# A change to a kernel

A Trainium2 kernel in raw Bass. Each change is traced through the code before it is run; then its result is given, and at the end why.

## The inputs

From the reference program:

~~~python
kernel_name = 'mk_cond_resid_d4_seqx_r4_10edf6'
~~~

The reference program's inputs, by name, type and shape:

~~~text
x: float32 [32, 64, 512]
itok_Bx257_0_4111: int32 [32, 257]
itok_B_37_3939: int32 [32]
itok_B_0_7: int32 [32]
itok_B_0_3: int32 [32]
itok_B_0_6: int32 [32]
L0_cond_Wq: float32 [512, 512]
L0_cond_Wk: float32 [256, 512]
L0_cond_Wv: float32 [256, 512]
L0_cond_Wo: float32 [512, 512]
L0_cond_q_norm_scale: float32 [64]
L0_cond_k_norm_scale: float32 [64]
L0_cond_k_blocks: float32 [4112, 4, 16, 64]
L0_cond_v_blocks: float32 [4112, 4, 16, 64]
L1_cond_weights: float32 [8, 64, 64]
L2_cond_W_base: float32 [512, 512]
L2_cond_Wt: float32 [512, 512]
L2_cond_A: float32 [4, 16, 512]
L2_cond_B_w: float32 [4, 512, 16]
L2_cond_Wp: float32 [512, 512]
L2_cond_scaling: float32 [4]
L3_cond_W: float32 [512, 512]
L3_cond_A: float32 [8, 16, 512]
L3_cond_Bm: float32 [8, 512, 16]
L3_cond_scalings: float32 [8]
~~~

## The kernel

This version passes the check below. Parts that the changes do not touch are left out, as marked.

~~~python
import concourse.bass as bass
from concourse import mybir
from contextlib import ExitStack
import numpy as np
NB, NT, D = 32, 64, 512
G, HD = 4, 64
BLOCK, WINDOW, NSLOT = 16, 256, 257
NPOOL = 16 * NSLOT
TILES = NB // 2
C = D // 128
WS = 21
NW = 5
WK = WS * BLOCK
CH = 3
KP = WK // CH
PAIRS = 2 * KP // BLOCK
SINGLES = KP // BLOCK
PAIR_W = 8 * (PAIRS - 1) + KP
SINGLE_W = 16 * (SINGLES - 1) + KP
NE2, NE3, RANK = 4, 8, 16
STAGES = 3
RING = 8
NONE = 4096
NEG = 1.0e30
_WIDTHS = [[("inv", 32), ("tpos", 1), ("wpos", 1), ("win", 1), ("toff", NW * BLOCK), ("code", 1)],
# ... lines 26 to 28 left out
CONST, NCONST = {}, [0, 0, 0]
# ... lines 30 to 35 left out
    def put(name, a):
        k, c, w = CONST[name]
        t[k][:a.shape[0], c:c + w] = a.reshape(a.shape[0], w)
# ... lines 39 to 66 left out
class Tile:
    def __init__(self, j, c, size=4):
        self.j, self.c, self.size = j, c, size
    def n(self, per, plus):
        return self.j * (self.size * per) + (per * self.c + plus)
    def part(self, u):
        return 2 * self.c + u
    def b(self, u, per, plus):
        return self.j * (2 * self.size * per) + (per * self.part(u) + plus)
    def ring(self, u, pieces):
        q, r = divmod(self.part(u), RING)
        return r, self.j * (16 * pieces) + 16 * pieces * (q + 1)
def after(eng, sem, value):
    if not isinstance(value, int) or value > 0:
        eng.wait_ge(sem, value)
def build(nc, xt, xtok, kvrows, wkv, wq, wo, qs, ks, w1, wb, wt, a2t, b2t, wpt, s2, w3, a3t, b3t, s3,
          table, kvl, picks, const, constf, constl, out):
    f32, i32, f16, f32r = mybir.dt.float32, mybir.dt.int32, mybir.dt.float16, mybir.dt.float32r
    ALU, ACT, AX = mybir.AluOpType, mybir.ActivationFunctionType, mybir.AxisListType.X
    ctx = ExitStack()
    with ctx:
        def sb(name, shape, dt=f32):
            return ctx.enter_context(nc.sbuf_tensor(name, shape, dt))
        def sem(name):
            return ctx.enter_context(nc.semaphore(name))
        newkv = nc.dram_tensor("newkv", [NB * NT, 2 * G * HD], f32).ap()
        newkv_t = newkv.rearrange("(n p) f -> n p f", p=128)
        cst = [sb("cst", [128, NCONST[0]]), sb("cst_few", [NB, NCONST[1]]), sb("cst_late", [128, NCONST[2]])]
        def con(name, rows=128):
            k, c, w = CONST[name]
            return cst[k][0:rows, c:c + w]
        ident = con("ident")
        w1_tab = nc.dram_tensor("w1_tab", [8, 64, 64], f32).ap()
        down2_tab = nc.dram_tensor("down2_tab", [NE2, 128, C, RANK], f32).ap()
        down3_tab = nc.dram_tensor("down3_tab", [NE3, 128, C, RANK], f32).ap()
        up2_tab = nc.dram_tensor("up2_tab", [NE3 * NE2 * RANK, 512], f32).ap()
        up3_tab = nc.dram_tensor("up3_tab", [NE3 * RANK, 512], f32).ap()
        wide = sb("wide", [128, 2, C, 512])
        wt_s, wpt_s = wide[:, 0], wide[:, 1]
# ... lines 106 to 136 left out
        xt_s = [sb("xt_s0", [128, C, 128])]
# ... lines 138 to 147 left out
        w1i = [sb(f"w1i{i}", [128, 128]) for i in range(2)]
        m23_s = [sb(f"m23_{w}", [128, C, 512], f32r) for w in ("hi", "lo")]
        wq_s = [sb(f"wq_{w}", [128, C, 512], f32r) for w in ("hi", "lo")]
        xq_s = [sb(f"xq_{w}", [128, C, 128], f32r) for w in ("hi", "lo")]
        wo_s = [sb(f"wo_{w}", [128, C, 512], f32r) for w in ("hi", "lo")]
        qt_s = sb("qt_s", [128, 512])
        early_ctx = ctx.enter_context(ExitStack())
        def early(name, shape, dt=f32):
            return early_ctx.enter_context(nc.sbuf_tensor(name, shape, dt))
        wkv_s = early("wkv_s", [128, C, 512])
        kvo = [early(f"kvo{i}", [128, 512]) for i in range(4)]
        costab["k"], sintab["k"] = early("kcos", [128, TILES, 64]), early("ksin", [128, TILES, 64])
        xq_first = early("xq_first", [128, C, 128])
        xt_s += [early(f"xt_s{i}", [128, C, 128]) for i in range(1, 4)]
        stage = [early(f"stage{i}", [128, 512]) for i in range(STAGES)]
        w1_s = early("w1_s", [64, 8, 64])
        setup_ctx = ctx.enter_context(ExitStack())
        def setup(name, shape, dt=f32):
            return setup_ctx.enter_context(nc.sbuf_tensor(name, shape, dt))
        ang = setup("ang", [128, TILES, 32])
# ... lines 168 to 178 left out
        setup_ctx.close()
        wb_s = early("wb_s", [128, C, 512])
        w3_s = early("w3_s", [128, C, 512])
        b3_s = early("b3_s", [128, 512])
        a3_s = early("a3_s", [128, C, 128])
        down2_s = early("down2_s", [128, NE2, C, RANK])
        down3_s = early("down3_s", [128, NE3, C, RANK])
        up2t_s = early("up2t_s", [128, C, 2, 64])
        up2_s = early("up2_s", [128, 512])
        cross = early("cross", [128, 64])
        cross_s = early("cross_s", [128, NE3, 64])
        a2_s = early("a2_s", [128, C, 64])
        b2_s = early("b2_s", [128, C, 64])
        early_ctx.close()
        windows_more = sb("windows_more", [128, 4 * CH * 512])
        kv_s = [w[0:KP, CH * 512 * i:CH * 512 * (i + 1)].rearrange("p (c n) -> p c n", c=CH)
                for w in (windows, windows_more) for i in range(4)]
        up_s = [sb(f"up_s{i}", [128, 512]) for i in range(NE3 // 2)]
        kt_s = [sb(f"kt_s{p}", [128, WK]) for p in range(2)]
        mask = [sb(f"mask{i}", [128, WK]) for i in range(2)]
        xtok_s = sb("xtok_s", [128, 512])
        down_sel = [sb(f"down_sel{i}", [128, C, 64]) for i in range(2)]
        pt_s = [sb(f"pt_s{i}", [KP, CH, 128]) for i in range(G)]
        up_sel = [sb(f"up_sel{i}", [128, 512]) for i in range(2)]
        ot_s = [sb(f"ot_{w}", [128, 4, 128], f32r) for w in ("hi", "lo")]
        x1 = sb("x1", [128, 512])
        x2t = sb("x2t", [128, C, 128])
        x2s = [sb(f"x2_{w}", [128, C, 128], f32r) for w in ("hi", "lo")]
        zm = sb("zm", [128, 128])
        xo = sb("xo", [128, 512])
        gb = [ctx.enter_context(nc.psum_tensor(f"gb{i}", [128, 512], f32)) for i in range(2)]
        sbk = [ctx.enter_context(nc.psum_tensor(f"sbk{i}", [128, 512], f32)) for i in range(2)]
        tb = [ctx.enter_context(nc.psum_tensor(f"tb{i}", [128, 512], f32)) for i in range(2)]
        ob = [ctx.enter_context(nc.psum_tensor(f"ob{i}", [128, 512], f32)) for i in range(2)]
        names = """l_const l_few l_late l_table l_kvc l_kv l_scale l_wt l_wpt l_wb l_w3 l_ab3 l_w1 l_scl l_picks
            set_dve blk_ready zeroed tab_ready sin_done slot_ready scale_ready qtab_ready
            blkd_ready blkrow_mm blkrow_ev covered same_ready rows0_ready rows1_ready later_ready lose_mm wcode_ready win_mm rows_ready
            idx_mm idx_ready down2_mm down2_ev down3_mm down3_ev up2t_mm up2t_ev up2_mm up2_ev cross_mm cross_ev cross_ready
            wb_ident w3_ident w1_ident m23_mm m23_hi m23_lo b3_scaled up_mm up_ev up_stored tabs_stored split_hi split_lo
            ka_mm k_sq k_copied k_ss k_ms k_rstd k_t2 k_n k_rot
            wo_begun q_mm q_sq q_ss q_ms q_rstd q_n q_t2 q_rot qt_mm qt_ready l_xq xq_hi xq_lo
            kt_mm kt_ev s_mm mask_band mask_ready negs_ready exp_done rinv_ready prob_ready
            pt_mm pt_ev pv_mm ot_hi ot_lo idx_copied
            wo_mm x1_ready l_xtok l1_mm x2_hi x2_lo x2_ready z_mm z_ready out_mm xo_ready stored""".split()
        S = {n: sem(n) for n in names}
        l_wkv = [sem(f"l_wkv{i}") for i in range(C)]
        l_stage = [sem(f"l_stage{i}") for i in range(STAGES)]
        l_xt = [sem(f"l_xt{i}") for i in range(4)]
        kv_stored = [sem(f"kv_stored{i}") for i in range(4)]
        kv_old = [sem(f"kv_old{i}") for i in range(RING)]
# ... lines 229 to 231 left out
        def wait_alone(eng, *waits):
            waits = [(sem, v if isinstance(v, int) else eng.snap(eng.to_reg(v)))
                     for sem, v in waits if not isinstance(v, int) or v > 0]
            if waits:
                eng.wait_ge(S["l_const"], 16)
                for sem, v in waits:
                    eng.wait_ge(sem, v)
        splits = [(w[0][:, c], w[1][:, c], src[:, c]) for w, src in ((wq_s, wq), (wo_s, wo)) for c in range(C)]
        HALF_A = TILES // 2
        def angle_table(eng, w, n):
            a, b = n // 2, n % 2
            tab, wave = ((costab, cosx), (costab, cosx), (sintab, nsinx), (sintab, sinx))[n]
            scale = nscale[w][:, 32 * (a ^ b):32 * (a ^ b) + 32].unsqueeze(1).to_broadcast([128, TILES, 32])
            return eng.tensor_tensor(tab[w][:, :, 32 * b:32 * b + 32], wave[:], scale, ALU.mult)
        @block.sync
        def _(sp):
            def load_xt(n, i):
                sp.dma_start(xt_s[i][:], xt[n]).then_inc(l_xt[i], 16)
            load_xt(0, 0)
            for c in range(C):
                sp.dma_start(wkv_s[:, c], wkv[:, c]).then_inc(l_wkv[c], 16)
            load_xt(1, 1)
            sp.wait_ge(l_wkv[2], 16)
            for i in range(2, 4):
                load_xt(i, i)
            for w, src in (("q", qs), ("k", ks)):
                sp.dma_start(nscale[w][:], src.partition_broadcast(128)).then_inc(S["l_scale"], 16)
            def store_kv(n):
                sp.wait_ge(S["k_rot"], n + 1)
                sp.dma_start(newkv_t[n], kvo[n % 4][:]).then_inc(kv_stored[n % 4], 16)
            pieces = [(w1_s[:], w1.rearrange("s a b -> a s b"), "l_w1")]
            pieces += [(wt_s[:, c], wt[:, c], "l_wt") for c in range(C)] + [(a2_s[:], a2t, "l_wt")]
            pieces += [(wpt_s[:, c], wpt[:, c], "l_wpt") for c in range(C)] + [(b2_s[:], b2t, "l_wpt")]
            late_pieces = [(w[:, c], src[:, c], name) for c in range(C) for w, src, name in ((wb_s, wb, "l_wb"), (w3_s, w3, "l_w3"))]
            late_pieces += [(a3_s[:], a3t, "l_ab3"), (b3_s[:], b3t, "l_ab3")]
            for n in range(TILES):
                if n < TILES - 4:
                    sp.wait_ge(S["ka_mm"], n + 1)
                    load_xt(n + 4, n % 4)
                if n >= 2:
                    store_kv(n - 2)
                if n == 0:
                    sp.dma_start(xq_first[:], xt[0]).then_inc(S["l_xq"], 16)
                if n == TILES - 3:
                    sp.wait_ge(S["ka_mm"], TILES - 3)
                    sp.dma_start(xt_s[0][:], xt[1]).then_inc(S["l_xq"], 16)
                i = n if n < STAGES else n - 4 if n - 4 >= STAGES else len(splits)
                if i < len(splits):
                    if i >= STAGES:
                        sp.wait_ge(S["split_lo"], i - STAGES + 1)
                    sp.dma_start(stage[i % STAGES][:], splits[i][2]).then_inc(l_stage[i % STAGES], 16)
                if n == HALF_A:
                    sp.wait_ge(S["qtab_ready"], 1)
                    sp.wait_ge(S["rows_ready"], 1)
                    sp.wait_ge(S["rows0_ready"], 1)
                    sp.wait_ge(S["later_ready"], 1)
                for dst, src, name in pieces[max(n - 1, 0):n] + late_pieces[2 * max(n - HALF_A, 0):2 * max(n - HALF_A + 1, 0)]:
                    sp.dma_start(dst, src).then_inc(S[name], 16)
            store_kv(TILES - 2)
# ... lines 291 to 297 left out
            def store_up_tables():
                for e in range(NE3 // 2):
                    sp.wait_ge(S["up_ev"], e + 1)
                    sp.dma_start(up2_tab[128 * e:128 * e + 128], up_s[e][:]).then_inc(S["up_stored"], 16)
                sp.wait_ge(S["up_stored"], 16 * NE3 // 2)
            def load_xq(n, before):
                after(sp, S["xq_lo"], before)
                sp.dma_start(xt_s[0][:], xt[n]).then_inc(S["l_xq"], 16)
            def load_picked(t, layer=True, up=True):
                i = t.c % 2
# ... lines 308 to 320 left out
            def store_out(n, ready):
                sp.wait_ge(S["xo_ready"], ready)
                sp.dma_start(out[n], xo[:]).then_inc(S["stored"], 16)
# ... lines 324 to 355 left out
        def _(pool):
# ... lines 357 to 360 left out
            def root(w, h, value):
                pool.wait_ge(S[w + "_ms"], value)
                nc.gpsimd.tensor_tensor(nr[w]["rstd"][:], nr[w]["ms"][:], half[:, 0:h], ALU.pow).then_inc(S[w + "_rstd"], 1)
            P = nc.gpsimd
# ... lines 365 to 373 left out
            def add_identity(w, loaded, done):
                pool.wait_ge(S[loaded[0]], loaded[1])
                for c in range(C):
                    d = w[:, c, 128 * c:128 * c + 128]
                    last = P.tensor_tensor(d, d, ident, ALU.add)
                last.then_inc(S[done], 1)
# ... lines 380 to 408 left out
            def copy_index(t, u, k):
                i = (t.part(u) + k) % RING
                n = t.b(u, 1, k)
                src = idx_all[:, n:n + 1, :] if isinstance(n, int) else idx_all[:, bass.ds(n, 1), :]
                nc.gpsimd.tensor_copy(idx_b[i][:], src.rearrange("p a k -> p (a k)")).then_inc(S["idx_copied"], 1)
            kvpairs = kvrows.rearrange("(n a) f -> n (a f)", a=2)
            def gather_pair(t, u, k):
                r, done = t.ring(u + k, 2)
                nc.gpsimd.indirect_dma_start(
                    kv_s[r][:, 0:2, :].rearrange("p a f -> p (a f)"), None, kvpairs,
                    bass.IndirectOffsetOnAxis(ap=idx_b[r][:, 0:1], axis=0),
                    bounds_check=NPOOL * BLOCK // 2 - 1, oob_is_err=False).then_inc(kv_old[r], 16)
            def gather_single(t, u, k):
                r, done = t.ring(u + k, 2)
                nc.gpsimd.indirect_dma_start(
                    kv_s[r][:, 2, :], None, kvrows, bass.IndirectOffsetOnAxis(ap=idx_b[r][:, CH:CH + 1], axis=0),
                    bounds_check=NPOOL * BLOCK - 1, oob_is_err=False).then_inc(kv_old[r], 16)
            def gather_new(t, u, k):
                r, done = t.ring(u + k, CH)
                for c in range(CH):
                    nc.gpsimd.indirect_dma_start(
                        kv_s[r][:, c, :], None, newkv, bass.IndirectOffsetOnAxis(ap=idx_b[r][:, (1, 2, 4)[c]:(1, 2, 4)[c] + 1], axis=0),
                        bounds_check=NB * NT - 1, oob_is_err=False).then_inc(kv_new[r], 16)
# ... lines 432 to 457 left out
            def lay_over(t, u, k):
                r, done = t.ring(u + k, 2)
                wait_alone(pool, (kv_old[r], done))
                gather_new(t, u, k)
# ... lines 462 to 501 left out
        def _(act):
# ... lines 503 to 506 left out
            act.dma_start(cst[1][:], constf).then_inc(S["l_few"], 16)
            for d, s in ((scl2[0:64], s2), (scl2[64:128], s2), (scl3[:], s3)):
                act.dma_start(d, s).then_inc(S["l_scl"], 16)
            act.dma_start(picks_s[:], picks).then_inc(S["l_picks"], 16)
            def key_copy(n):
                i = n % 4
                act.wait_ge(S["ka_mm"], n + 1)
                after(act, kv_stored[i], 16 * (n // 4))
                nc.scalar.activation(kvo[i][:], gb[n % 2][:], ACT.Copy).then_inc(S["k_copied"], 1)
            def key_square(n):
                after(act, S["k_ss"], n - 1)
                act.wait_ge(S["k_copied"], n + 1)
                nc.scalar.activation(nr["k"]["sq"][n % 2][:], kvo[n % 4][:, 0:256].rearrange("p (g d) -> p g d", g=G),
                                     ACT.Square).then_inc(S["k_sq"], 1)
            key_copy(0)
            key_copy(1)
            act.wait_ge(S["tab_ready"], 1)
            nc.scalar.activation(sinx[:], rest[:], ACT.Sin)
            nc.scalar.activation(nsinx[:], rest[:], ACT.Sin, scale=-1.0)
            nc.scalar.activation(cosx[:], turns[:], ACT.Sin).then_inc(S["sin_done"], 1)
            def square(n, bank):
                act.wait_ge(S["q_mm"], n)
                nc.scalar.activation(nr["q"]["sq"][0][:], bank[:].rearrange("p (h d) -> p h d", h=8),
                                     ACT.Square).then_inc(S["q_sq"], 1)
            def queries(n, used, bank):
                act.wait_ge(S["qt_mm"], n)
                after(act, S["s_mm"], used)
                nc.scalar.activation(qt_s[:], bank[:], ACT.Copy).then_inc(S["qt_ready"], 1)
            HW = WS * NB // 2
            def evac(dst, src, ready, done):
                act.wait_ge(S[ready], 1)
                nc.scalar.activation(dst, src, ACT.Copy).then_inc(S[done], 1)
            brow = blkrow[:].rearrange("p s b -> p (s b)")
            def split_high(i):
                act.wait_ge(l_stage[i % STAGES], 16 * (i // STAGES + 1))
                nc.scalar.activation(splits[i][0], stage[i % STAGES][:], ACT.Copy).then_inc(S["split_hi"], 1)
            def xq_high(count, src, ready):
                act.wait_ge(S["l_xq"], 16 * count if isinstance(count, int) else ready)
                after(act, S["q_mm"], count - 1)
                nc.scalar.activation(xq_s[0][:], src[:], ACT.Copy).then_inc(S["xq_hi"], 1)
            def m23_high(c, bank):
                act.wait_ge(S["m23_mm"], c + 1)
                nc.scalar.activation(m23_s[0][:, c], bank[:], ACT.Copy).then_inc(S["m23_hi"], 1)
            for i in range(2):
                evac(brow[:, HW * i:HW * i + HW], ob[i][0:NB, 0:HW], "blkrow_mm", "blkrow_ev")
            key_square(0)
            key_square(1)
            for n in range(2, TILES):
                key_copy(n)
                key_square(n)
                if n == 3:
                    xq_high(1, xq_first, 16)
                if 5 <= n < 5 + len(splits):
                    split_high(n - 5)
                if n == 11:
                    evac(idx_all[:], tb[0][0:KP, 0:(2 + CH) * NB].rearrange("p (k b) -> p b k", b=NB), "idx_mm", "idx_ready")
                    square(1, sbk[0])
                if n == 13:
                    evac(down2_s[:].rearrange("p e c r -> p c e r"),
                         ob[0][:, 0:256].rearrange("p (c e r) -> p c e r", c=C, e=NE2), "down2_mm", "down2_ev")
                    queries(1, 0, sbk[1])
                if n == 14:
                    evac(up2t_s[:], ob[1][:, 0:256].rearrange("p (c r) -> p c r", c=C).unsqueeze(2).to_broadcast([128, C, 2, 64]),
                         "up2t_mm", "up2t_ev")
            xq_high(2, xt_s[0], 32)
            for c in range(C):
                m23_high(c, (tb[0], tb[1], ob[0], ob[1])[c])
            def keys(t, u, k, parts=range(2)):
                for p in parts:
                    act.wait_ge(S["kt_mm"], t.b(u, 2, 2 * k + p + 1))
                    after(act, S["s_mm"], t.b(u, 4, 4 * (k - 1) + 2 * p + 2))
                    nc.scalar.activation(kt_s[p][:], tb[p][:, 0:WK], ACT.Copy).then_inc(S["kt_ev"], 1)
            def exps(t, u, k, g):
                i = (t.part(u) + k) % 2
                act.wait_ge(S["negs_ready"], t.b(u, 4, 4 * k + g + 1))
                after(act, S["pt_mm"], t.b(u, 4, 4 * (k - 2) + g + 1))
                nc.scalar.activation(prob[i][:, g, :], neg_s[:, g, :], ACT.Exp, bias=negmax[:, g:g + 1], scale=-1.0,
                                     accum_out=psum_p[i][:, g:g + 1]).then_inc(S["exp_done"], 1)
            def probs_t(t, u, g):
                act.wait_ge(S["pt_mm"], t.b(u, 4, g + 1))
                after(act, S["pv_mm"], t.b(u, 2, g // 2 - 1))
                nc.scalar.activation(pt_s[g][:], tb[g % 2][0:KP, 0:CH * 128].rearrange("p (c q) -> p c q", c=CH),
                                     ACT.Copy).then_inc(S["pt_ev"], 1)
            def attn_out(t, u):
                act.wait_ge(S["pv_mm"], t.b(u, 2, 2))
                after(act, S["wo_mm"], t.n(1, 0))
                nc.scalar.activation(ot_s[0][:, :, 64 * u:64 * u + 64],
                                     ob[u][:, 0:256].rearrange("p (k t) -> p k t", k=4), ACT.Copy).then_inc(S["ot_hi"], 1)
            def copy_bank(src, dst, ready, value, done):
                act.wait_ge(S[ready], value)
                nc.scalar.activation(dst, src, ACT.Copy).then_inc(S[done], 1)
            def layer1(t):
                copy_bank(gb[1][:].rearrange("p (c t) -> p c t", c=C), x2t[:], "l1_mm", t.n(1, 0), "x2_ready")
            def layer1_high(t):
                copy_bank(x2t[:], x2s[0][:], "x2_ready", t.n(1, 0), "x2_hi")
            def layer3(t):
                act.wait_ge(S["out_mm"], t.n(1, 0))
                act.wait_ge(S["stored"], t.n(16, 0))
                nc.scalar.activation(xo[:], gb[0][:], ACT.Copy).then_inc(S["xo_ready"], 1)
            def tile(t, first, last, more):
                if not first:
# ... lines 608 to 613 left out
                if first:
                    act.wait_ge(S["up2_mm"], 1)
                    act.wait_ge(S["l_scl"], 48)
                    nc.scalar.activation(up2_s[:], gb[1][:], ACT.Copy, scale=scl2[:]).then_inc(S["up2_ev"], 1)
                exps(t, 0, 1, 0)
                probs_t(t, 0, 2)
# ... lines 620 to 668 left out
        def _(dve):
            n_set = [0]
            def link(ins):
                n_set[0] += 1
                ins.then_inc(S["set_dve"], 1)
                dve.wait_ge(S["set_dve"], n_set[0])
            V = nc.vector
# ... lines 676 to 697 left out
            MAGIC = 1.5 * 2.0 ** 23
# ... lines 699 to 717 left out
            def norm_rotate(w, h, src, dst, tab, value, sq, gate=None, before=None, midway=None, between=None):
                def done(step):
                    return S[w + "_" + step]
                k = nr[w]
                dve.wait_ge(done("sq"), value)
                V.reduce_sum(k["ss"][:], k["sq"][sq][:], AX).then_inc(done("ss"), 1)
                dve.wait_ge(done("ss"), value)
                V.tensor_scalar(k["ms"][:], k["ss"][:], 1.0 / HD, 1e-6, ALU.mult, ALU.add).then_inc(done("ms"), 1)
                cos, sin = (x[w][:, tab:tab + 1, :] if isinstance(tab, int) else x[w][:, bass.ds(tab, 1), :] for x in (costab, sintab))
                if w == "k":
                    dve.wait_ge(S["k_copied"], value)
                if before:
                    before()
                V.tensor_tensor(k["t1"][:], src, cos.to_broadcast([128, h, 64]), ALU.mult)
                V.tensor_tensor(k["t2"][:, :, 0:32], src[:, :, 32:64], sin[:, :, 0:32].to_broadcast([128, h, 32]), ALU.mult)
                V.tensor_tensor(k["t2"][:, :, 32:64], src[:, :, 0:32], sin[:, :, 32:64].to_broadcast([128, h, 32]),
                                ALU.mult).then_inc(done("t2"), 1)
                if midway:
                    midway()
                dve.wait_ge(done("t2"), value)
                V.tensor_tensor(k["t1"][:], k["t1"][:], k["t2"][:], ALU.add).then_inc(done("n"), 1)
                if between:
                    between()
                if gate:
                    gate()
                dve.wait_ge(done("rstd"), value)
                dve.wait_ge(done("n"), value)
                V.tensor_tensor(dst, k["t1"][:], k["rstd"][:].unsqueeze(2).to_broadcast([128, h, 64]),
                                ALU.mult).then_inc(done("rot"), 1)
            def key_tile(n):
                k = kvo[n % 4][:, 0:256].rearrange("p (g d) -> p g d", g=G)
                norm_rotate("k", 4, k, k, n, n + 1, n % 2)
            def split_low(i):
                hi, lo, _ = splits[i]
                dve.wait_ge(S["split_hi"], i + 1)
                V.tensor_tensor(lo, stage[i % STAGES][:], hi.bitcast(f32), ALU.subtract).then_inc(S["split_lo"], 1)
            def split_xq(count, src):
                dve.wait_ge(S["xq_hi"], count)
                V.tensor_tensor(xq_s[1][:], src[:], xq_s[0][:].bitcast(f32), ALU.subtract).then_inc(S["xq_lo"], 1)
            def query_tile(t, plus, before, midway, between, bank):
                norm_rotate("q", 8, bank[:].rearrange("p (h d) -> p h d", h=8), qrot[:].rearrange("p (h d) -> p h d", h=8),
                            t.n(1, plus), t.n(1, plus + 1), 0, before=before, midway=midway, between=between,
                            gate=lambda: after(dve, S["qt_mm"], t.n(1, plus)))
            dve.wait_ge(S["blkrow_ev"], 2)
            brow = blkrow[:].rearrange("p s b -> p (s b)")
# ... lines 763 to 766 left out
            dve.wait_ge(S["same_ready"], 1)
            dve.wait_ge(S["l_few"], 16)
            V.tensor_tensor(later[:], same[:, :, (WS - NW) * NB:], con("order", NB).rearrange("p (j e) -> p j e", j=NW),
                            ALU.mult).then_inc(S["later_ready"], 1)
            key_tile(1)
            key_tile(2)
            dve.wait_ge(S["lose_mm"], 1)
            V.scalar_tensor_tensor(wcode[:], tb[0][0:NB, 0:NW * BLOCK], 0.0, code[:], ALU.is_equal, ALU.mult).then_inc(S["wcode_ready"], 1)
            key_tile(3)
            HW = WS * NB // 2
            dve.wait_ge(S["win_mm"], 1)
            for i in range(2):
                w = ob[i][0:BLOCK, 0:HW]
                link(V.tensor_scalar(none[:, HW * i:HW * i + HW], w, 0.0, float(NONE), ALU.is_equal, ALU.mult))
                last = V.scalar_tensor_tensor(fresh_rows[:, HW * i:HW * i + HW], w, -1.0, none[:, HW * i:HW * i + HW], ALU.add, ALU.add)
            last.then_inc(S["rows_ready"], 1)
            key_tile(4)
            split_xq(1, xq_first)
            for n in range(5, 12):
                key_tile(n)
                if n - 5 < len(splits):
                    split_low(n - 5)
            dve.wait_ge(S["qtab_ready"], 1)
            query_tile(Tile(0, 0), 0, None, None, None, sbk[0])
            for n in range(12, TILES):
                key_tile(n)
                if n - 5 < len(splits):
                    split_low(n - 5)
            link(V.tensor_scalar(start[:], k0f[:], -16.0, con("wpos"), ALU.mult, ALU.add))
            link(V.scalar_tensor_tensor(start[:], r0f[:], 1.0, start[:], ALU.add, ALU.max))
            V.scalar_tensor_tensor(band[:], r0f[:], float(WINDOW), start[:], ALU.add, ALU.add)
            link(V.tensor_scalar(start[:], start[:], -1.0, 0.25, ALU.mult, ALU.add))
            link(V.scalar_tensor_tensor(limit[:], r0f[:], WINDOW + 0.25, start[:], ALU.add, ALU.mult))
            def m23_low(c, bank):
                dve.wait_ge(S["m23_hi"], c + 1)
                V.tensor_tensor(m23_s[1][:, c], bank[:], m23_s[0][:, c].bitcast(f32), ALU.subtract).then_inc(S["m23_lo"], 1)
            split_xq(2, xt_s[0])
            for c in range(C):
                m23_low(c, (tb[0], tb[1], ob[0], ob[1])[c])
            def make_mask(t, u, k):
                m = mask[(t.part(u) + k) % 2]
                n = t.b(u, 1, k)
                col = (lambda a: a[:, n:n + 1]) if isinstance(n, int) else (lambda a: a[:, bass.ds(n, 1)])
                V.scalar_tensor_tensor(m[:], con("diff"), col(band), con("diff"), ALU.subtract, ALU.mult).then_inc(S["mask_band"], 1)
                dve.wait_ge(S["mask_band"], t.b(u, 1, k + 1))
                V.tensor_scalar(m[:], m[:], col(limit), -NEG, ALU.is_gt, ALU.mult).then_inc(S["mask_ready"], 1)
            def scores(t, u, k, heads=range(G)):
                dve.wait_ge(S["mask_ready"], t.b(u, 1, k + 1))
                for g in heads:
                    wait_alone(dve, (S["s_mm"], t.b(u, 4, 4 * k + g + 1)),
                               (S["exp_done"], t.b(u, 4, 4 * (k - 1) + g + 1)))
                    V.tensor_tensor_reduce(out=neg_s[:, g, :], in0=sbk[g % 2][:, 0:WK], in1=mask[(t.part(u) + k) % 2][:],
                                           scale=-1.0 / 16, scalar=3.0e38, op0=ALU.add, op1=ALU.min,
                                           accum_out=negmax[:, g:g + 1]).then_inc(S["negs_ready"], 1)
            def inverse(t, u, k, p):
                i = (t.part(u) + k) % 2
                dve.wait_ge(S["exp_done"], t.b(u, 4, 4 * k + 2 * p + 2))
                V.reciprocal(rinv[i][:, 2 * p:2 * p + 2], psum_p[i][:, 2 * p:2 * p + 2]).then_inc(S["rinv_ready"], 1)
            def norm(t, u, k, heads):
                i = (t.part(u) + k) % 2
                dve.wait_ge(S["rinv_ready"], t.b(u, 2, 2 * k + heads[0] // 2 + 1))
                for g in heads:
                    V.tensor_scalar(prob[i][:, g, :], prob[i][:, g, :], rinv[i][:, g:g + 1], None, ALU.mult).then_inc(S["prob_ready"], 1)
            def attn_residual(t):
                dve.wait_ge(S["wo_mm"], t.n(1, 0))
                dve.wait_ge(S["l_xtok"], t.n(16, 0))
                V.tensor_tensor(x1[:], gb[1][:], xtok_s[:], ALU.add).then_inc(S["x1_ready"], 1)
            def split_x2(t):
                dve.wait_ge(S["x2_hi"], t.n(1, 0))
                V.tensor_tensor(x2s[1][:], x2t[:], x2s[0][:].bitcast(f32), ALU.subtract).then_inc(S["x2_lo"], 1)
            def split_attn(t, u):
                dve.wait_ge(S["ot_hi"], t.b(u, 1, 1))
                V.tensor_tensor(ot_s[1][:, :, 64 * u:64 * u + 64], ob[u][:, 0:256].rearrange("p (k t) -> p k t", k=4),
                                ot_s[0][:, :, 64 * u:64 * u + 64].bitcast(f32), ALU.subtract).then_inc(S["ot_lo"], 1)
            def own_ranks(t):
                dve.wait_ge(S["z_mm"], t.n(1, 0))
                V.tensor_tensor(zm[:], ob[1][:, 0:128], con("same_u"), ALU.mult).then_inc(S["z_ready"], 1)
# ... lines 844 to 853 left out
                def before():
                    scores(t, 0, 1, (0, 1))
                def midway():
                    inverse(t, 0, 1, 0)
                    norm(t, 0, 1, (0, 1))
                def between():
                    if first:
                        carry(0)
                        carry(1)
# ... lines 863 to 887 left out
            def carry(e):
                dve.wait_ge(S["up2_ev"], 1)
                dve.wait_ge(S["up_mm"], e + 1)
                V.scalar_tensor_tensor(up_s[e][:], (gb[1], ob[1], gb[0], ob[1])[e][:], scl2[:], up2_s[:],
                                       ALU.mult, ALU.add).then_inc(S["up_ev"], 1)
# ... lines 893 to 909 left out
        def _(pe):
            mm = nc.tensor.matmul
            def dense(bank, lhs, rhs, more=None):
                for c in range(C):
                    last = mm(bank, lhs(c), rhs(c), start=(c == 0), stop=(c == C - 1 and more is None))
                return last
            def dense3(bank, lhs, rhs, low, more=False, begun=None):
                for c in range(C):
                    for b in range(2):
                        last = mm(bank, lhs(0, c), rhs(b, c), start=(c == 0 and b == 0), stop=False)
                        if begun and c == 0 and b == 0:
                            last.then_inc(begun, 1)
                pe.wait_ge(*low)
                for c in range(C):
                    last = mm(bank, lhs(1, c), rhs(0, c), start=False, stop=(c == C - 1 and not more))
                return last
            INDEX_PART = 2
            def lay_index(part):
                if part == 0:
                    pe.wait_ge(S["rows0_ready"], 1)
                    pe.wait_ge(S["rows1_ready"], 1)
                for n in range(INDEX_PART * part, min(INDEX_PART * (part + 1), WS)):
                    if n < PAIRS:
                        begin = 8 * (PAIRS - 1 - n)
                        last = mm(tb[0][0:KP, 0:CH * NB], con("pair", BLOCK)[:, begin:begin + KP],
                                  pair_rows[:, n].rearrange("p k b -> p (k b)"), start=(n == 0), stop=(n == PAIRS - 1))
                    else:
                        begin = 16 * (WS - 1 - n)
                        last = mm(tb[0][0:KP, CH * NB:(CH + 2) * NB], con("single", BLOCK)[:, begin:begin + KP],
                                  single_rows[:, n - PAIRS].rearrange("p k b -> p (k b)"), start=(n == PAIRS), stop=(n == WS - 1))
                    if n == WS - 1:
                        last.then_inc(S["idx_mm"], 1)
            def key_tile(n, index_from=None):
                r = n % 4
                pe.wait_ge(l_xt[r], 16 * (n // 4) + 16)
                after(pe, S["k_copied"], n - 1)
                for c in range(C):
                    last = mm(gb[n % 2][:], xt_s[r][:, c, :], wkv_s[:, c, :], start=(c == 0), stop=(c == C - 1))
                    if c == C - 1:
                        last.then_inc(S["ka_mm"], 1)
                    if index_from is not None:
                        lay_index(index_from + c)
            def queries(count, bank):
                pe.wait_ge(S["xq_hi"], count)
                dense3(bank[:], lambda p, c: xq_s[p][:, c, :], lambda p, c: wq_s[p][:, c, :],
                       (S["xq_lo"], count)).then_inc(S["q_mm"], 1)
            def queries_t(n, bank):
                pe.wait_ge(S["q_rot"], n)
                o = bank[:].rearrange("p (a v q t) -> p a q v t", a=2, v=2, q=2)
                for k in range(4):
                    last = nc.tensor.transpose(o[:, k // 2, k % 2], qrot[:, 128 * k:128 * k + 128], ident)
                last.then_inc(S["qt_mm"], 1)
            pe.wait_ge(l_xt[0], 16)
            for c in range(C):
                pe.wait_ge(l_wkv[c], 16)
                last = mm(gb[0][:], xt_s[0][:, c, :], wkv_s[:, c, :], start=(c == 0), stop=(c == C - 1))
            last.then_inc(S["ka_mm"], 1)
            key_tile(1)
            HW = WS * NB // 2
# ... lines 969 to 998 left out
            def narrow(bank, width, lhs, rhs, ks=range(C)):
                for k in ks:
                    for c in range(C):
                        last = mm(bank[:, width * k:width * k + width], lhs(c, k), rhs(c), start=(c == 0), stop=(c == C - 1))
                return last
# ... lines 1004 to 1008 left out
            key_tile(14)
            pe.wait_ge(S["l_wpt"], 16 * (C + 1))
            narrow(ob[1], 64, lambda c, k: wpt_s[:, c, 128 * k:128 * k + 128], lambda c: b2_s[:, c, :]).then_inc(S["up2t_mm"], 1)
            key_tile(15)
            pe.wait_ge(S["wb_ident"], 1)
# ... lines 1014 to 1036 left out
            def keys_t(t, u, k):
                r, done = t.ring(u + k, CH)
                pe.wait_ge(kv_new[r], done)
                for p in range(2):
                    after(pe, S["pt_ev"], t.b(u, 4, 4 * (k - 2) + 3 + p))
                    for c in range(CH):
                        last = nc.tensor.transpose(tb[p][:, KP * c:KP * c + KP], kv_s[r][:, c, 128 * p:128 * p + 128],
                                                   ident[0:KP, 0:KP])
                    last.then_inc(S["kt_mm"], 1)
            def scores(t, u, k, heads):
                if (t.part(u) + k) % 2 == 0 and heads[0] == 0:
                    pe.wait_ge(S["qt_ready"], t.n(1, (u + k) // 2 + 1))
                for g in heads:
                    p, h = g // 2, g % 2
                    if h == 0:
                        pe.wait_ge(S["kt_ev"], t.b(u, 2, 2 * k + p + 1))
                    after(pe, S["negs_ready"], t.b(u, 4, 4 * k + g - 1))
                    v = (u + k) % 2
                    half_rows = slice(64 * h, 64 * h + 64)
                    mm(sbk[h][:, 0:WK], qt_s[half_rows, 256 * p + 128 * v:256 * p + 128 * v + 128], kt_s[p][half_rows, :],
                       start=True, stop=True).then_inc(S["s_mm"], 1)
            def probs_t(t, u, g, last_batch):
                i = t.part(u) % 2
                if g >= 2:
                    pe.wait_ge(S["pt_ev"], t.b(u, 4, g - 1))
                elif last_batch:
                    pe.wait_ge(S["pt_ev"], t.b(u, 4, g - 1))
                else:
                    pe.wait_ge(S["kt_ev"], t.b(u, 2, 2 + g + 1))
                pe.wait_ge(S["prob_ready"], t.b(u, 4, g + 1))
                for c in range(CH):
                    last = nc.tensor.transpose(tb[g % 2][0:KP, 128 * c:128 * c + 128], prob[i][:, g, KP * c:KP * c + KP], ident)
                last.then_inc(S["pt_mm"], 1)
            def values(t, u, p):
                r, _ = t.ring(u, CH)
                pe.wait_ge(S["pt_ev"], t.b(u, 4, 2 * p + 2))
                after(pe, S["ot_lo"], t.b(u, 1, -1))
                for c in range(CH):
                    for h in range(2):
                        g = 2 * p + h
                        last = mm(ob[u][64 * h:64 * h + 64, 128 * p:128 * p + 128], kv_s[r][:, c, 256 + 64 * g:320 + 64 * g],
                                  pt_s[g][:, c, :], start=(c == 0), stop=(c == CH - 1))
                last.then_inc(S["pv_mm"], 1)
            def project(t, more=True):
                pe.wait_ge(S["qt_ready"], t.n(1, 1) if more else TILES)
                pe.wait_ge(S["ot_hi"], t.b(0, 1, 0))
                dense3(gb[1][:], lambda p, c: ot_s[p][:, c, :], lambda p, c: wo_s[p][:, c, :],
                       (S["ot_lo"], t.b(0, 1, 0)), begun=S["wo_begun"]).then_inc(S["wo_mm"], 1)
            def picked(t, w, each):
                count = (each * (t.n(1, -1) // 2 + 1) if isinstance(t.j, int)
                         else t.j * (t.size // 2 * each) + each * ((t.c - 1) // 2 + 1))
                pe.wait_ge(l_pick[w][(t.c + 1) % 2], count)
            def layer1(t):
                pe.wait_ge(S["x1_ready"], t.n(1, 0))
                picked(t, "w1", 32)
                for c in range(C):
                    last = mm(gb[1][:, 128 * c:128 * c + 128], x1[:, 128 * c:128 * c + 128], w1i[(t.c + 1) % 2][:], start=True, stop=True)
                last.then_inc(S["l1_mm"], 1)
            def ranks(t):
                pe.wait_ge(S["x2_ready"], t.n(1, 0))
                picked(t, "down", 64)
                for c in range(C // 2):
                    for h in range(2):
                        k = C // 2 * h + c
                        last = mm(ob[1][64 * h:64 * h + 64, 0:128], down_sel[(t.c + 1) % 2][:, k], x2t[:, k, :],
                                  start=(c == 0), stop=(c == C // 2 - 1))
                last.then_inc(S["z_mm"], 1)
            def layer3(t, queries_in_bank):
                if queries_in_bank:
                    pe.wait_ge(S["q_t2"], t.n(1, 2))
                pe.wait_ge(S["x2_hi"], t.n(1, 0))
                dense3(gb[0][:], lambda p, c: x2s[p][:, c, :], lambda p, c: m23_s[p][:, c, :],
                       (S["x2_lo"], t.n(1, 0)), more=True)
            def layer3_ranks(t):
                pe.wait_ge(S["z_ready"], t.n(1, 0))
                picked(t, "up", 128)
                mm(gb[0][:], zm[:], up_sel[(t.c + 1) % 2][:], start=False, stop=True).then_inc(S["out_mm"], 1)
            def tile(t, first, last):
                if not first:
# ... lines 1116 to 1164 left out
            keys_t(t0, 0, 0)
            pe.wait_ge(S["k_copied"], TILES - 1)
            pe.wait_ge(S["l_ab3"], 32)
            narrow(gb[0], 128, lambda c, k: wb_s[:, c, 128 * k:128 * k + 128], lambda c: a3_s[:, c, :], range(2))
# ... lines 1169 to 1171 left out
            scores(t0, 0, 0, (2, 3))
            pe.wait_ge(S["k_copied"], TILES)
            dense(gb[1][:], lambda c: up2t_s[:, c, :, :].rearrange("p a r -> p (a r)"),
                  lambda c: w3_s[:, c, :]).then_inc(S["up2_mm"], 1)
# ... lines 1176 to 1192 left out
def kernel(x, itok_Bx257_0_4111, itok_B_37_3939, itok_B_0_7, itok_B_0_3, itok_B_0_6,
# ... lines 1194 to 1198 left out
    def chunks(a):
        a = np.asarray(a)
        return np.ascontiguousarray(a.reshape(-1, 128, a.shape[1]).transpose(1, 0, 2))
# ... lines 1202 to 1219 left out
        b2t=chunks(np.asarray(L2_cond_B_w).transpose(1, 0, 2).reshape(D, NE2 * RANK)),
        wpt=chunks(np.asarray(L2_cond_Wp).T),
# ... lines 1222 to 1233 left out
    args = {n: nc.dram_tensor(n + "_dram", a.shape, mybir.dt.from_np(a.dtype), kind="ExternalInput").ap()
            for n, a in arrays.items()}
    out = nc.dram_tensor("out_dram", (TILES, 128, D), mybir.dt.float32, kind="ExternalOutput").ap()
# ... lines 1237 to 1240 left out
~~~

## The check

Each version is built for the chip and then run in the instruction-level simulator with its race detector on. The run must end, and the outputs must be finite and agree with the reference within bounds. A version can fail by a data race, a semaphore race, a deadlock, NaN or inf, wrong values, a read of memory that it has not written, or a refusal by the build. The simulator fills memory that was never written with NaN and refuses most reads of bytes that still belong to an earlier tile.

## Change 1, to the kernel above

~~~diff
--- before.py
+++ after.py
@@ -188,7 +188,8 @@
         cross = early("cross", [128, 64])
         cross_s = early("cross_s", [128, NE3, 64])
         a2_s = early("a2_s", [128, C, 64])
-        b2_s = early("b2_s", [128, C, 64])
+        b2_s = xq_first[:].rearrange("p c n -> p (c n)")[:, 0:C * 64].rearrange("p (c r) -> p c r", c=C)
+        xk_s = [[early(f"xk_{w}{i}", [128, C, 128], f32r) for w in ("hi", "lo")] for i in range(2)]
         early_ctx.close()
         windows_more = sb("windows_more", [128, 4 * CH * 512])
         kv_s = [w[0:KP, CH * 512 * i:CH * 512 * (i + 1)].rearrange("p (c n) -> p c n", c=CH)
@@ -215,7 +216,7 @@
             blkd_ready blkrow_mm blkrow_ev covered same_ready rows0_ready rows1_ready later_ready lose_mm wcode_ready win_mm rows_ready
             idx_mm idx_ready down2_mm down2_ev down3_mm down3_ev up2t_mm up2t_ev up2_mm up2_ev cross_mm cross_ev cross_ready
             wb_ident w3_ident w1_ident m23_mm m23_hi m23_lo b3_scaled up_mm up_ev up_stored tabs_stored split_hi split_lo
-            ka_mm k_sq k_copied k_ss k_ms k_rstd k_t2 k_n k_rot
+            wkv_hi wkv_lo xk_hi xk_lo ka_mm k_sq k_copied k_ss k_ms k_rstd k_t2 k_n k_rot
             wo_begun q_mm q_sq q_ss q_ms q_rstd q_n q_t2 q_rot qt_mm qt_ready l_xq xq_hi xq_lo
             kt_mm kt_ev s_mm mask_band mask_ready negs_ready exp_done rinv_ready prob_ready
             pt_mm pt_ev pv_mm ot_hi ot_lo idx_copied
@@ -238,6 +239,7 @@
                     eng.wait_ge(sem, v)
         splits = [(w[0][:, c], w[1][:, c], src[:, c]) for w, src in ((wq_s, wq), (wo_s, wo)) for c in range(C)]
         HALF_A = TILES // 2
+        SPLIT_A = TILES // 2
         def angle_table(eng, w, n):
             a, b = n // 2, n % 2
             tab, wave = ((costab, cosx), (costab, cosx), (sintab, nsinx), (sintab, sinx))[n]
@@ -261,19 +263,22 @@
                 sp.dma_start(newkv_t[n], kvo[n % 4][:]).then_inc(kv_stored[n % 4], 16)
             pieces = [(w1_s[:], w1.rearrange("s a b -> a s b"), "l_w1")]
             pieces += [(wt_s[:, c], wt[:, c], "l_wt") for c in range(C)] + [(a2_s[:], a2t, "l_wt")]
-            pieces += [(wpt_s[:, c], wpt[:, c], "l_wpt") for c in range(C)] + [(b2_s[:], b2t, "l_wpt")]
+            pieces += [(wpt_s[:, c], wpt[:, c], "l_wpt") for c in range(C)] + [(b2_s, b2t, "l_wpt")]
             late_pieces = [(w[:, c], src[:, c], name) for c in range(C) for w, src, name in ((wb_s, wb, "l_wb"), (w3_s, w3, "l_w3"))]
             late_pieces += [(a3_s[:], a3t, "l_ab3"), (b3_s[:], b3t, "l_ab3")]
             for n in range(TILES):
                 if n < TILES - 4:
-                    sp.wait_ge(S["ka_mm"], n + 1)
+                    if n >= SPLIT_A:
+                        sp.wait_ge(S["xk_lo"], n - SPLIT_A + 1)
+                    else:
+                        sp.wait_ge(S["ka_mm"], n + 1)
                     load_xt(n + 4, n % 4)
                 if n >= 2:
                     store_kv(n - 2)
                 if n == 0:
                     sp.dma_start(xq_first[:], xt[0]).then_inc(S["l_xq"], 16)
                 if n == TILES - 3:
-                    sp.wait_ge(S["ka_mm"], TILES - 3)
+                    sp.wait_ge(S["xk_lo"], TILES - 3 - SPLIT_A)
                     sp.dma_start(xt_s[0][:], xt[1]).then_inc(S["l_xq"], 16)
                 i = n if n < STAGES else n - 4 if n - 4 >= STAGES else len(splits)
                 if i < len(splits):
@@ -513,6 +518,10 @@
                 act.wait_ge(S["ka_mm"], n + 1)
                 after(act, kv_stored[i], 16 * (n // 4))
                 nc.scalar.activation(kvo[i][:], gb[n % 2][:], ACT.Copy).then_inc(S["k_copied"], 1)
+            def xk_high(n):
+                act.wait_ge(l_xt[n % 4], 16 * (n // 4) + 16)
+                after(act, S["ka_mm"], n - 1 if n >= SPLIT_A + 2 else 0)
+                nc.scalar.activation(xk_s[n % 2][0][:], xt_s[n % 4][:], ACT.Copy).then_inc(S["xk_hi"], 1)
             def key_square(n):
                 after(act, S["k_ss"], n - 1)
                 act.wait_ge(S["k_copied"], n + 1)
@@ -553,7 +562,11 @@
             key_square(1)
             for n in range(2, TILES):
                 key_copy(n)
+                if n >= SPLIT_A - 2 and n + 2 < TILES:
+                    xk_high(n + 2)
                 key_square(n)
+                if 2 <= n < 2 + C:
+                    nc.scalar.activation(m23_s[0][:, n - 2], wkv_s[:, n - 2], ACT.Copy).then_inc(S["wkv_hi"], 1)
                 if n == 3:
                     xq_high(1, xq_first, 16)
                 if 5 <= n < 5 + len(splits):
@@ -747,6 +760,13 @@
             def key_tile(n):
                 k = kvo[n % 4][:, 0:256].rearrange("p (g d) -> p g d", g=G)
                 norm_rotate("k", 4, k, k, n, n + 1, n % 2)
+            def wkv_low(c):
+                dve.wait_ge(S["wkv_hi"], c + 1)
+                V.tensor_tensor(m23_s[1][:, c], wkv_s[:, c], m23_s[0][:, c].bitcast(f32), ALU.subtract).then_inc(S["wkv_lo"], 1)
+            def xk_low(n):
+                hi, lo = xk_s[n % 2]
+                dve.wait_ge(S["xk_hi"], n - SPLIT_A + 1)
+                V.tensor_tensor(lo[:], xt_s[n % 4][:], hi[:].bitcast(f32), ALU.subtract).then_inc(S["xk_lo"], 1)
             def split_low(i):
                 hi, lo, _ = splits[i]
                 dve.wait_ge(S["split_hi"], i + 1)
@@ -773,6 +793,7 @@
             dve.wait_ge(S["lose_mm"], 1)
             V.scalar_tensor_tensor(wcode[:], tb[0][0:NB, 0:NW * BLOCK], 0.0, code[:], ALU.is_equal, ALU.mult).then_inc(S["wcode_ready"], 1)
             key_tile(3)
+            wkv_low(0)
             HW = WS * NB // 2
             dve.wait_ge(S["win_mm"], 1)
             for i in range(2):
@@ -782,14 +803,22 @@
             last.then_inc(S["rows_ready"], 1)
             key_tile(4)
             split_xq(1, xq_first)
+            wkv_low(1)
             for n in range(5, 12):
                 key_tile(n)
+                if n == 5:
+                    wkv_low(2)
+                    wkv_low(3)
+                if n >= SPLIT_A - 2:
+                    xk_low(n + 2)
                 if n - 5 < len(splits):
                     split_low(n - 5)
             dve.wait_ge(S["qtab_ready"], 1)
             query_tile(Tile(0, 0), 0, None, None, None, sbk[0])
             for n in range(12, TILES):
                 key_tile(n)
+                if n + 2 < TILES:
+                    xk_low(n + 2)
                 if n - 5 < len(splits):
                     split_low(n - 5)
             link(V.tensor_scalar(start[:], k0f[:], -16.0, con("wpos"), ALU.mult, ALU.add))
@@ -941,14 +970,25 @@
                         last.then_inc(S["idx_mm"], 1)
             def key_tile(n, index_from=None):
                 r = n % 4
-                pe.wait_ge(l_xt[r], 16 * (n // 4) + 16)
                 after(pe, S["k_copied"], n - 1)
+                if n < SPLIT_A:
+                    pe.wait_ge(l_xt[r], 16 * (n // 4) + 16)
+                    for c in range(C):
+                        last = mm(gb[n % 2][:], xt_s[r][:, c, :], wkv_s[:, c, :], start=(c == 0), stop=(c == C - 1))
+                    last.then_inc(S["ka_mm"], 1)
+                    return
+                hi, lo = xk_s[n % 2]
+                pe.wait_ge(S["xk_hi"], n - SPLIT_A + 1)
+                pe.wait_ge(S["wkv_lo"], C)
                 for c in range(C):
-                    last = mm(gb[n % 2][:], xt_s[r][:, c, :], wkv_s[:, c, :], start=(c == 0), stop=(c == C - 1))
-                    if c == C - 1:
-                        last.then_inc(S["ka_mm"], 1)
+                    for b in range(2):
+                        mm(gb[n % 2][:], hi[:, c, :], m23_s[b][:, c, :], start=(c == 0 and b == 0), stop=False)
                     if index_from is not None:
                         lay_index(index_from + c)
+                pe.wait_ge(S["xk_lo"], n - SPLIT_A + 1)
+                for c in range(C):
+                    last = mm(gb[n % 2][:], lo[:, c, :], m23_s[0][:, c, :], start=False, stop=(c == C - 1))
+                last.then_inc(S["ka_mm"], 1)
             def queries(count, bank):
                 pe.wait_ge(S["xq_hi"], count)
                 dense3(bank[:], lambda p, c: xq_s[p][:, c, :], lambda p, c: wq_s[p][:, c, :],
~~~

### Trace

1. Hunks in order.
   - `b2_s` becomes a view of `xq_first`. Four early f32r buffers `xk_s[2][hi, lo]` of [128, 4, 128] appear.
   - Semaphores `wkv_hi wkv_lo xk_hi xk_lo` are added, and `SPLIT_A = 8`.
   - Sync queue: `b2_s` is passed as a pattern. The reload of `xt_s` waits on `xk_lo` for n = 8..11, as does the `xt[1]` load at n = 13.
   - ScalarE: `xk_high(n + 2)` for n = 6..13, and copies of `wkv_s` into `m23_s[0]` for n = 2..5.
   - VectorE: `wkv_low(0..3)` and `xk_low(8..15)`.
   - TensorE: `key_tile` for n >= 8 runs twelve f32r matmuls from `xk_s` and `m23_s` into `gb[n % 2]`. For n < 8 it returns before any `lay_index`.

2. Does the b2 load overwrite `xq_first` while it is still needed? `pieces` is w1 (0), wt (1-4), a2 (5), wpt (6-9), b2 (10), and `pieces[max(n - 1, 0):n]` issues piece 10 at n = 11. That trip first waits `xk_lo >= 4`, which is `xk_low(11)` on VectorE after `key_tile(9)`. The readers are `xq_high(1, xq_first, 16)` on ScalarE at n = 3 and `split_xq(1, xq_first)` on VectorE after `key_tile(4)`. The latter waits `xq_hi`, and VectorE's queue is strict FIFO by the Trainium skill (TensorE: Matmul & The Clock Gate). Both reads precede the increment. The view has 4*64 = 256 of 512 columns, and the reader `b2_s[:, c, :]` waits `l_wpt` 16*(C + 1) = 80.

3. What reuses the bytes of `b2_s` later? Early offsets: wkv_s 8 KiB, kvo 8, kcos and ksin 8, so `xq_first` sits at 24-26 KiB. After `early_ctx.close()`, `windows_more` takes 24 KiB and `up_s[0]` comes next. `carry(0)` writes `up_s[0]` after `up2_ev` and `up_mm`. The printed `up2_mm` group comes after the `up2t_mm` group on TensorE, and `up2_ev` follows `up2_mm`. The b2 read is therefore over.

4. Who writes `m23_s` before the first f32r key tile? ScalarE at n = 2..5: `m23_s[0][:, n - 2], wkv_s[:, n - 2]`. There is no direct wait on `l_wkv` at these copies, but `key_copy(2)` waited `ka_mm >= 3`, and TensorE waited every `l_wkv[c]` before tile 0 ended. VectorE `wkv_low(c)` waits `wkv_hi >= c + 1`. TensorE waits `wkv_lo` 4. All four chunks of both halves exist by then.

5. Can the real m23 values land on wkv halves still in use? `m23_high(c)` waits `m23_mm`, and `wb_ident` is waited on by TensorE only after `key_tile(15)`. Some lines after it are left out, but the evacuation into `m23_s` is printed after the ScalarE loop, where `key_copy(15)` has waited `ka_mm >= 16`. That increment sits on the last matmul of tile 15, and matmuls complete in order. `m23_low` follows `m23_hi`. The reuse is ordered.

6. `xk_s` production, first trip: ScalarE n = 6 runs `xk_high(8)`, waiting `l_xt[0] >= 16*2 + 16 = 48`. Loads into slot 0 up to tile 8 are tiles 0, 4, 8, the last of these issued at sync n = 4, so 48 is reached. VectorE after `key_tile(6)`: `xk_low(8)` waits `xk_hi >= 1`. TensorE tile 8 waits `xk_hi` 1, `wkv_lo` 4, `xk_lo` 1.
   Middle: `xk_high(10)` waits `ka_mm >= 9`, so tile 8 has finished reading `xk_s[0]`; `xk_low(10)` inherits this through `xk_hi` 3.
   Last: `xk_high(15)` at n = 13 waits `l_xt[3] >= 64` and `ka_mm >= 14`; `xk_low(15)` after `key_tile(13)` makes `xk_lo` 8. Both counters end at 8, and each is incremented by one engine only.

7. `xt_s` reload. For n = 8..11 the old tile n now has readers on ScalarE and VectorE instead of TensorE. `xk_lo >= n - 7` means `xk_low(n)` is done, and that waited for `xk_high(n)`. For n = 4..7 the tile is read by TensorE only, and `ka_mm >= n + 1` remains. At n = 13, `xk_lo >= 5` means tile 12 in slot 0 was consumed. `l_xt` never carries two loads in flight, since the next load of a slot follows a wait on the previous one.

8. Is there a cycle? Tile n needs `xk_hi` from ScalarE trip n - 2 and `xk_lo` from VectorE after `key_tile(n - 2)`.
   ScalarE n = 11 blocks on `idx_mm` and `q_mm`. Before that it issues `key_copy(11)`, `xk_high(13)` and `key_square(11)`. VectorE has `key_tile(11)` and `xk_low(13)` ahead of `query_tile`, so once `idx_mm` is met TensorE can likely run through tile 13. Tile 14 already needed `k_copied` 13, so no new block stands before the queries.
   ScalarE n = 13 blocks on `down2_mm` and `qt_mm`; before that come `xk_high(15)` and `key_square(13)`, enough for `xk_low(15)`.
   Sync: tile 15 is loaded at n = 11 after `xk_lo` 4 from VectorE trip 9. `store_kv(9)` in that trip comes after the load. Trip 10's `store_kv(8)` needs `k_rot` 9, and ScalarE passes n = 8 by needing tile 10, loaded at n = 6. No wait points back on itself.

9. Does the early return drop index work? `index_from` is ignored for n < 8. The calls lie in omitted lines, so the tiles that carry it are not known. `lay_index` covers 21 slots at two per part, i.e. 11 parts, and three tiles of four parts suffice. `idx_mm` is awaited at ScalarE n = 11, which tiles 8..11 can satisfy. For n >= 8 the parts still run between the chunk matmuls, in bank `tb[0]` and not in `gb`.

10. PSUM: tile n waits `k_copied >= n - 1` first, so the bank's previous tile was copied out. Only c == 0, b == 0 has `start`, only the final low product has `stop`, and the twelve accumulate in one bank of 512 columns. Operands are f32r on both sides, of the form that `dense3` uses. hi*hi + hi*lo + lo*hi keeps near fp32 accuracy, since only lo*lo is dropped.

11. Do the `xk_s` bytes belong to a setup buffer still in use? The setup allocations are left out. From the close of setup: 8 + 8 + 2 + 2 + 0.5 + 1 + 2 + 2 + 0.25 + 2 + 1 = 28.75 KiB, so `xk_s` covers 28.75 to 36.75. Its first writer, ScalarE at n = 6, does not wait `rows_ready` or `qtab_ready`, as the sync queue does at n == HALF_A. Whether setup reaches 28.75 KiB cannot be formed. `a2_s` at 27.75 is loaded at n = 6, before that gate, and waits on `k_rot` 5 only. This remains the open risk.

12. At the other end, early memory is 40 + 36.75 = 76.75 KiB, and the printed late buffers total 67328 bytes, 65.75 KiB. `xk_s` starts at 68.75 KiB, so none of the printed late buffers overlays it. Early peak grows by 7 KiB; the permanent total has omitted parts, so the space sum cannot be formed. Four more semaphores fit as far as the printed names count.

13. Forecast: no fault follows from the printed lines. The riskiest new access is the ScalarE write of `xk_s` beside setup memory, whose extent is left out. The riskiest printed one, reuse of each `xk_s` pair, is closed by `after(act, S["ka_mm"], n - 1 if n >= SPLIT_A + 2 else 0)`. A pass is expected, with a data race over setup bytes as the next possibility.

Verdict before the run: it passes the check (chance of passing: 77 in 100).

### Result

The version passed the check.

## Why change 1 passed

A near version failed with a data race:

~~~text
RaceCondition: Single-core race (core 0)
WRITE(pt_s3) without proper synchronization with prior op READ(w1_s) that updates tabs_stored to 16, but this WRITE only waited on tabs_stored >= 0. The prior op is SDMA packets on HWDGE queue of SP (qSPDynamicHW) engines 0,1,2,3,4,5,6,7,8,9,10,11,12,13,14,15 (#69 on engine 0).
Prior Instruction I-161 :  SP DMACopy wait:S[w1_ident]>=1 out=[dt.float32@w1_tab_set:[[64, 64], [4096, 8], [1, 64]]] in=[dt.float32@w1_s_set:[[512, 64], [64, 8], [1, 64]]] queue=qSPDynamicHW mode=Copy oob_is_err=True cce_op=AluOpType.bypass single_packet=False ant_dge_precooked=False  update:S[tabs_stored]+=16
[cut]
~~~

From that version to this one:

~~~diff
--- before.py
+++ after.py
@@ -156,5 +156,4 @@
             return early_ctx.enter_context(nc.sbuf_tensor(name, shape, dt))
         wkv_s = early("wkv_s", [128, C, 512])
-        xk_s = [[early(f"xk_{w}{i}", [128, C, 128], f32r) for w in ("hi", "lo")] for i in range(2)]
         kvo = [early(f"kvo{i}", [128, 512]) for i in range(4)]
         costab["k"], sintab["k"] = early("kcos", [128, TILES, 64]), early("ksin", [128, TILES, 64])
@@ -191,4 +190,5 @@
         a2_s = early("a2_s", [128, C, 64])
         b2_s = xq_first[:].rearrange("p c n -> p (c n)")[:, 0:C * 64].rearrange("p (c r) -> p c r", c=C)
+        xk_s = [[early(f"xk_{w}{i}", [128, C, 128], f32r) for w in ("hi", "lo")] for i in range(2)]
         early_ctx.close()
         windows_more = sb("windows_more", [128, 4 * CH * 512])
~~~

The easiest place to break was where the 8 KiB of `xk_s` goes on the allocation stack. After `early_ctx.close()` the late buffers reuse the early bytes, so each pair of owners needs its own ordering.

Counted from `wkv_s`, `w1_s` lies at 38 to 40 KiB in the passing version, under `xtok_s` (37.25 to 39.25) and `down_sel0` (39.25 to 40.25). `pt_s3` lies at 45.75 to 47.25, under `wb_s` (40 to 48). TensorE reads `wb_s` in its queue, and `probs_t` writes `pt_s` after a `pt_mm` wait.

The near version put `xk_s` straight after `wkv_s`. That moved `w1_s` to 46 to 48, onto `pt_s3`. The message names this pair: I-161, an SP DMA, reads `w1_s` and raises `tabs_stored`, while the write to `pt_s3` "only waited on tabs_stored >= 0". The printed ScalarE `probs_t` waits `pt_mm` and `pv_mm`, neither of which shows that the DMA has read.

Placed last, at 70.25 to 78.25, `xk_s` moves no older buffer and lies past the printed late buffers, which end at 65.75. The rule comes from the code's stack and the message. The writers of `xtok_s` and `down_sel` are left out, so what orders them after the DMA is not shown.

On a chip. No chip run of this version is shown, and a pass in the simulator leaves that open.

The trace in hindsight. Step 12 decided the placement, with wrong figures. Step 11's sum has "0.5 + 1" for `down2_s` and `down3_s`; 256 and 512 floats are 1 and 2 KiB, so its "28.75 to 36.75" is 30.25 to 38.25, and "a2_s at 27.75" is 29.25. Step 11 also says a2 "waits on `k_rot` 5 only"; the same trip first waits `ka_mm` 7. Step 12's "76.75" is 78.25 and "68.75" is 70.25; its conclusion stands, since the printed late buffers end at 65.75.

The trace did not name the shift of `w1_s` that the near version shows.

Steps 9 and 11 rested on left-out lines. The pass settles, for the simulated run, the doubts over setup bytes, index parts and space.

To carry over. When a buffer is added to a stack whose bytes later buffers reuse, recompute the offsets of every buffer allocated after it and check each new early and late pair for a wait, DMA reads included.
